# A change to a kernel

A Trainium2 kernel in Tile. Each change is traced through the code before it is run; then its result is given, and at the end why.

## The inputs

The reference program's inputs, by name, type and shape:

~~~text
x: float32 [3125, 64]
src: int32 [100000]
dst: int32 [100000]
edge_attr_64: float32 [100000, 64]
edge_type_8: int32 [100000]
edge_weight: float32 [100000]
L0_gnn_W0: float32 [64, 64]
L0_gnn_b0: float32 [64]
L0_gnn_a0: float32 [1, 128]
L0_gnn_ab0: float32 [1]
L0_gnn_W1: float32 [64, 64]
L0_gnn_b1: float32 [64]
L0_gnn_a1: float32 [1, 128]
L0_gnn_ab1: float32 [1]
L0_gnn_W2: float32 [64, 64]
L0_gnn_b2: float32 [64]
L0_gnn_a2: float32 [1, 128]
L0_gnn_ab2: float32 [1]
L1_gnn_u: float32 [16, 64]
L1_gnn_W1a: float32 [128, 128]
L1_gnn_b1a: float32 [128]
L1_gnn_W1b: float32 [128, 64]
L1_gnn_b1b: float32 [64]
L1_gnn_W2a: float32 [192, 128]
L1_gnn_b2a: float32 [128]
L1_gnn_W2b: float32 [128, 64]
L1_gnn_b2b: float32 [64]
L2_gnn_weight: float32 [8, 64, 64]
L2_gnn_self_loop_w: float32 [64, 64]
L3_gnn_W1p: float32 [128, 64]
L3_gnn_b1p: float32 [128]
L3_gnn_W1n: float32 [128, 64]
L3_gnn_b1n: float32 [128]
L3_gnn_W2p: float32 [64, 128]
L3_gnn_b2p: float32 [64]
L3_gnn_W2n: float32 [64, 128]
L3_gnn_b2n: float32 [64]
~~~

## The kernel

This version passes the check below. Parts that the changes do not touch are left out, as marked.

~~~python
from contextlib import ExitStack
import concourse.bass as bass
import concourse.tile as tile
from concourse import mybir
from concourse.bass import ds
from concourse.masks import make_identity
from concourse._compat import with_exitstack
F32 = mybir.dt.float32
BF = mybir.dt.bfloat16
F16 = mybir.dt.float16
I32 = mybir.dt.int32
U16 = mybir.dt.uint16
AF = mybir.ActivationFunctionType
OP = mybir.AluOpType
AX = mybir.AxisListType
PSUM = bass.MemoryType.PSUM
DRAM = bass.MemoryType.DRAM
N, D, E, R, H = 3125, 64, 100000, 8, 128
P = 128
T = 25
NP = T * P
EP, EC = 125, 800
W, NT = 8, 3
NW = (N + W - 1) // W
CAP = NT * P
G = 4
KEYS = T * W
BLK = 32
# ... lines 29 to 34 stand in the diff
DW = 64
NPAIR = NP * NP
NA = NPAIR + E
SPAN = 64
NQ1, NQ2 = 16, 2
SC1 = 450
# ... lines 41 to 46 stand in the diff
    return bass.IndirectOffsetOnAxis(ap=ap, axis=0)
def bc(a, *shape):
    return a.to_broadcast(list(shape))
def row_bc(v, n):
    return v.rearrange("(o f) -> o f", o=1).to_broadcast([P, n])
def col(v):
    return v.rearrange("(f o) -> f o", o=1)
def raise_flag(k, pool, x, p=P):
    nc = k.nc
    f = pool.tile([P, 1], F32, name="flg", tag="flg", bufs=2)
    nc.vector.tensor_reduce(f[:p], x, axis=AX.X, op=OP.max)
    nc.vector.tensor_tensor(k.flag[:p], k.flag[:p], f[:p], op=OP.max)
def pow2_scale(k, pool, pp, bound, name):
    nc = k.nc
    b = pool.tile([1, 1], F32, name=name + "_b")
    e = pool.tile([1, 1], I32, name=name + "_e")
    s = pool.tile([1, 2], I32, name=name + "_s")
    nc.vector.tensor_scalar(b, bound, 2.0**-60, 2.0**100, op0=OP.max, op1=OP.min)
    nc.vector.tensor_scalar(e, b.bitcast(I32), 0x7F800000, None, op0=OP.bitwise_and)
    nc.vector.tensor_scalar(s[:, 0:1], e, -1.0, float((254 + 13) << 23), op0=OP.mult, op1=OP.add)
    nc.vector.tensor_scalar(s[:, 1:2], e, float(13 << 23), None, op0=OP.subtract)
    ps = pp.tile([P, 512], F32, name="pt")
    nc.tensor.matmul(ps[:, :2], k.ones[0:1, :], s.bitcast(F32), start=True, stop=True)
    o = pool.tile([P, 2], F32, name=name)
    nc.vector.tensor_copy(o, ps[:, :2])
    return o
def all_max(k, pool, pp, x, name):
# ... lines 74 to 77 left out
    nc.vector.tensor_reduce(m, pt[:1, :P], axis=AX.X, op=OP.max)
    return m
def load_chunk(k, t, src, g, eng):
    nc = k.nc
    lo = g * GW
    n = min(GW, N - lo)
    full = n // P
    if full:
        eng.dma_start(t[:, :full, :], src[lo : lo + full * P, :].rearrange("(t p) f -> p t f", p=P))
    if n % P:
        nc.vector.memset(t[:, full, :], 0.0)
        eng.dma_start(t[: n % P, full, :], src[lo + full * P : lo + n, :])
def store_chunk(nc, dst, x, t0, n):
    lo = t0 * P
    m = min(n * P, N - lo)
    full = m // P
    if full:
        nc.sync.dma_start(dst[lo : lo + full * P, :].rearrange("(t p) f -> p t f", p=P), x[:, :full, :])
    if m % P:
        nc.sync.dma_start(dst[lo + full * P : lo + m, :], x[: m % P, full, :])
def transpose_chunk(k, pp, dst, src, nf, n):
    nc = k.nc
    for c0 in range(0, n, 4):
        c1 = min(n, c0 + 4)
        pt = pp.tile([P, 512], F32, name="pt")
        for j in range(c0, c1):
            nc.tensor.transpose(pt[:nf, (j - c0) * P : (j - c0 + 1) * P], src[:, j, :], k.ident)
        nc.scalar.copy(dst[:nf, c0 * P : c1 * P], pt[:nf, : (c1 - c0) * P])
def layer_norm(k, sp, x, y):
    nc = k.nc
    n = x.shape[1]
# ... lines 109 to 111 left out
    nc.vector.tensor_tensor(y, x, y, op=OP.add)
    nc.vector.tensor_reduce(m, y, axis=AX.X, op=OP.add)
    nc.vector.tensor_scalar(m, m, 1.0 / D, None, op0=OP.mult)
    nc.vector.tensor_tensor(y, y, bc(m.unsqueeze(2), P, n, D), op=OP.subtract)
    nc.scalar.activation(q, y, AF.Square)
    nc.vector.tensor_reduce(v, q, axis=AX.X, op=OP.add)
    nc.scalar.activation(v, v, AF.Sqrt, bias=k.eps, scale=1.0 / D)
    nc.vector.reciprocal(v, v)
    nc.vector.tensor_tensor(x, y, bc(v.unsqueeze(2), P, n, D), op=OP.mult)
def edge_slots(k, A, sp, pp):
    nc = k.nc
    XW = EC + CAP - BLK
    raw = {}
    for n, q in (("dst", nc.sync), ("src", nc.scalar), ("edge_type_8", nc.sync)):
        t = sp.tile([EP, XW], I32, name="raw_" + n)
        raw[n] = t
        nc.gpsimd.memset(t[96:EP, EC:], 4095 if n == "dst" else 0)
        q.dma_start(t[: EP - 1], view(A[n], 0, [[EC, EP - 1], [1, XW]]))
        q.dma_start(t[EP - 1 :, :EC], view(A[n], (EP - 1) * EC, [[EC, 1], [1, EC]]))
    dst, src, ty = raw["dst"], raw["src"], raw["edge_type_8"]
    nb = EC // BLK
    tau = sp.tile([EP, G * P], U16, name="tau")
    nc.vector.tensor_copy(tau, k.wrow[:EP])
    bf = sp.tile([EP, nb], F32, name="bf")
    bi = sp.tile([EP, nb], I32, name="bi")
    nc.vector.tensor_scalar(bi, dst[:, 0:EC:BLK], 3, None, op0=OP.logical_shift_right)
    nc.vector.tensor_copy(bf, bi)
    one = sp.tile([EP, 1], BF, name="one")
    nc.vector.memset(one, 1.0)
    ind = sp.tile([EP, nb, G * P], BF, name="ind")
    for j in range(nb):
        nc.vector.tensor_scalar(ind[:, j, :], tau, bf[:, j : j + 1], None, op0=OP.is_gt)
    pk = sp.tile([EP, XW], I32, name="pk")
    tb = sp.tile([EP, XW], I32, name="tb")
# ... lines 146 to 149 left out
    for q in range(5):
        (nc.sync, nc.scalar)[q % 2].dma_start(
            k.xt[q * 625 : (q + 1) * 625, :].rearrange("(p b) c -> p b c", b=nb),
            view(pk, q * 25 * pst, [[pst, 25], [BLK, nb], [1, CAP]]),
        )
    pc = pp.tile([P, 512], F32, name="pt")
    for g in range(G):
        for j in range(nb):
            nc.tensor.matmul(pc[:, g : g + 1], ind[:, j, g * P : (g + 1) * P], one, start=(j == 0), stop=(j == nb - 1))
    cnt = sp.tile([P, G], F32, name="blk")
    nc.vector.tensor_scalar(cnt, pc[:, :G], 1.0, 1.0, op0=OP.max, op1=OP.subtract)
    ci = sp.tile([P, G], I32, name="blki")
# ... lines 162 to 168 stand in the diff
        for g in range(G):
            nc.tensor.transpose(ps[:, g * P : (g + 1) * P], sl[:, g, b * P : (b + 1) * P].bitcast(F32), k.ident)
        nc.scalar.copy(xs[:, :, b].bitcast(F32), ps)
    F = G * P * NT
    xf = xs.rearrange("p w b -> p (w b)")
    t1 = sp.tile([P, F], I32, name="t1")
    t2 = sp.tile([P, F], I32, name="t2")
    t3 = sp.tile([P, F], I32, name="t3")
    inv = sp.tile([P, F], BF, name="inv")
    w3 = lambda a: a.rearrange("p (w b) -> p w b", b=NT)
    nc.vector.tensor_scalar(t3, xf, 127, None, op0=OP.bitwise_and)
    nc.scalar.copy(k.slf, t3)
# ... lines 181 to 184 left out
    nc.vector.tensor_tensor(w3(inv), w3(t2), bc(k.wrow.unsqueeze(2), P, G * P, NT), op=OP.not_equal)
    nc.vector.tensor_scalar(inv, inv, 255.0, None, op0=OP.mult)
    nc.vector.tensor_tensor(k.key, t1, inv, op=OP.max)
    nv = sp.tile([P, 1], F32, name="nv")
    nc.vector.tensor_reduce(nv, inv, axis=AX.X, op=OP.add)
    ps = pp.tile([P, 512], F32, name="pt")
    nc.tensor.matmul(ps[:, 0:1], k.ones128, nv, start=True, stop=True)
    nc.vector.tensor_scalar(nv, ps[:, 0:1], float(255 * (F * P - E)), None, op0=OP.not_equal)
    nc.vector.tensor_tensor(k.flag, k.flag, nv, op=OP.max)
    nc.vector.tensor_scalar(t2, xf, 16, 0x700, op0=OP.logical_shift_right, op1=OP.bitwise_and)
    t4 = sp.tile([P, F], U16, name="t4")
    nc.vector.tensor_scalar(t4, t2, 16256.0, None, op0=OP.add)
    for q, t in enumerate((k.slf, k.key, t4.bitcast(BF))):
        nc.scalar.dma_start(k.fields[q], t)
def slot_iotas(k, pool):
    nc = k.nc
    it = pool.tile([P, KEYS, 2], I32, name="it")
    k.ioa, k.iob = pool.tile([P, P, 2], BF, name="ioa"), pool.tile([P, KEYS, 2], BF, name="iob")
    nc.gpsimd.iota(it, pattern=[[1, KEYS], [0, 2]], base=0, channel_multiplier=0)
    nc.vector.tensor_copy(k.iob, it)
    nc.vector.tensor_copy(k.ioa, k.iob[:, :P, :])
def one_hots(k, ap, o, sl, key):
    nc = k.nc
    v = lambda t, n: bc(t[:, o : o + 6].rearrange("p (j u) -> p j u", u=2).unsqueeze(2), P, 3, n, 2)
    a = ap.tile([P, 3, P, 2], BF, name="oa")
    b = ap.tile([P, 3, KEYS, 2], BF, name="ob")
    nc.vector.tensor_tensor(a, v(sl, P), bc(k.ioa.unsqueeze(1), P, 3, P, 2), op=OP.is_equal)
    nc.vector.tensor_tensor(b, v(key, KEYS), bc(k.iob.unsqueeze(1), P, 3, KEYS, 2), op=OP.is_equal)
    return a, b, v
def window_products(k, ps, a, b):
    for t in range(6):
        k.nc.tensor.matmul(
            ps[:, t // 3].rearrange("p s d -> p (s d)"), a[:, t // 2, :, t % 2], b[:, t // 2, :, t % 2], start=(t % 3 == 0), stop=(t % 3 == 2)
        )
def pair_counts(k, C, ap, pp):
    nc = k.nc
    ng = (NW + 1) // 2
    for g in range(ng):
# ... lines 223 to 231 stand in the diff
    f = [a3.tile([P, G * P * NT], BF, name=f"fld{q}", bufs=1) for q in range(3)]
    for q in range(3):
        nc.scalar.dma_start(f[q], k.fields[q])
    slot_iotas(k, k.sidx)
    stage = None
    for g in range(ng):
        a, b, v = one_hots(k, ap, 6 * g, f[0], f[1])
        a4 = ap.tile([P, 3, P, 2], BF, name="oc")
        nc.vector.tensor_tensor(a4, a, v(f[2], P), op=OP.mult)
        ps = pp.tile([P, 2, T, W], F32, name="pc")
        window_products(k, ps, a4, b)
        gg = g % 8
        if gg == 0:
            stage = a3.tile([P, T, P], U16, name="stage")
        nc.scalar.copy(stage[:, :, 16 * gg : 16 * gg + 16].rearrange("p s (w d) -> p w s d", d=W), ps)
        if gg == 7 or g == ng - 1:
            if gg < 7:
                nc.vector.memset(stage[:, :, 16 * (gg + 1) :], 0)
            nc.sync.dma_start(k.td[g // 8], stage.rearrange("p s d -> p (s d)"))
        yield
def to_columns(k, sp, pp, v, pad, out):
    nc = k.nc
    nf = E // P
    nb = nf // P
# ... lines 256 to 262 stand in the diff
    nc.scalar.dma_start(t[rb : rb + 1, nb, :tl], v[nf * P :].rearrange("(r e) -> r e", r=1))
    f = t
    if not isf:
        f = sp.tile([P, nb + 1, P], F32, name="ec_f", bufs=2)
        nc.scalar.copy(f, t)
    for b0 in range(0, nb + 1, 4):
        w = min(4, nb + 1 - b0)
        ps = pp.tile([P, 512], F32, name="pt")
        for b in range(w):
            nc.tensor.transpose(ps[:, b * P : (b + 1) * P], f[:, b0 + b, :], k.ident)
        lo, hi = b0 * P, min(NTL, (b0 + w) * P)
        nc.scalar.copy(out[:, lo:hi], ps[:, : hi - lo])
def zero_chunk(i):
    return min(T - 1, ((i + 1) * N // NTL + 100) // P)
# ... lines 277 to 291 stand in the diff
    nc.vector.tensor_copy(k.w0, row)
    ps = pp.tile([P, 512], F32, name="pt")
    nc.tensor.matmul(ps[:, :NG], k.ones[0:1, :], row, start=True, stop=True)
# ... lines 295 to 314 stand in the diff
    nc.scalar.dma_start(k.dld, dl)
    nc.scalar.dma_start(k.wcd, wc.rearrange("p a b -> p (a b)"))
def pair_tables(k, A, sp, pp):
    nc = k.nc
    XW = EC + SPAN
    r = {}
    for n in ("src", "dst"):
        t = sp.tile([EP, XW], I32, name="pt_" + n)
        r[n] = t
        nc.gpsimd.memset(t[0:1, :SPAN], -1)
        nc.scalar.dma_start(t[0:1, SPAN:], view(A[n], 0, [[EC, 1], [1, EC]]))
        nc.scalar.dma_start(t[1:], view(A[n], EC - SPAN, [[EC, EP - 1], [1, XW]]))
    w = sp.tile([EP, EC], F32, name="pt_w")
    nc.scalar.dma_start(w, A["edge_weight"].rearrange("(p c) -> p c", p=EP))
    src, dst = r["src"], r["dst"]
    key = sp.tile([EP, XW], I32, name="pkey")
    k0 = sp.tile([EP, XW], U16, name="k0")
    k1 = sp.tile([EP, XW], U16, name="k1")
    nc.vector.tensor_scalar(key, dst, 15, 12, op0=OP.bitwise_and, op1=OP.logical_shift_left)
    nc.vector.tensor_tensor(key, key, src, op=OP.bitwise_or)
    nc.vector.tensor_scalar(key, key, 0xFFFF, None, op0=OP.bitwise_and)
    nc.vector.tensor_copy(k0, key)
    nc.vector.tensor_copy(k1[:, : XW - 1], k0[:, 1:])
    pr = pp.tile([EP, 2, 512], F32, name="pr", bufs=1)
    for d in range(1, SPAN + 1):
        eq = sp.tile([EP, EC], BF, name="eq", bufs=3)
        o = k0[:, SPAN - d : XW - d] if d % 2 == 0 else k1[:, SPAN - 1 - d : XW - 1 - d]
        nc.vector.tensor_tensor(eq, k0[:, SPAN:], o, op=OP.is_equal)
        for h in range(2):
            nc.tensor.matmul(pr[:, h, : EC // 2], k.identb[:EP, :EP], eq[:, h * 400 : (h + 1) * 400], start=(d == 1), stop=(d == SPAN))
    fl = sp.tile([EP, EC], F32, name="fl")
    nc.vector.tensor_tensor(fl, dst[:, SPAN:], dst[:, SPAN - 1 : XW - 1], op=OP.is_lt)
    raise_flag(k, sp, fl, EP)
    nc.vector.tensor_tensor(fl, dst[:, SPAN:], dst[:, :EC], op=OP.is_equal)
    raise_flag(k, sp, fl, EP)
    rec = sp.tile([EP, EC, 4], F32, name="rec_")
    rank = rec[:, :, 1]
# ... lines 352 to 358 stand in the diff
    nc.vector.scalar_tensor_tensor(rec[:, :, 0], sf, float(NP), df, op0=OP.mult, op1=OP.add)
    tri = sp.tile([EP, EC], I32, name="tri", tag="tri")
    trf = sp.tile([EP, EC], F32, name="trf")
    nc.gpsimd.iota(tri, pattern=[[1, EC]], base=NPAIR, channel_multiplier=EC)
# ... lines 363 to 374 stand in the diff
    nc.vector.tensor_scalar(m1, m1, 8.0, None, op0=OP.mult)
    sc = pow2_scale(k, sp, pp, m1, "wsc_")
    nc.vector.tensor_copy(k.wsc, sc)
    nc.scalar.activation(rec[:, :, 2], w, AF.Copy, scale=k.wsc[:EP, 0:1])
    t = sp.tile([EP, EC], I32, name="tri", tag="tri")
    s_, d_ = src[:, SPAN:], dst[:, SPAN:]
    parts = ((d_, OP.logical_shift_right, 7, P * NP), (s_, OP.bitwise_and, 127, NP), (s_, OP.logical_shift_right, 7, P), (d_, OP.bitwise_and, 127, 1))
    for a, (x, o0, c0, m) in enumerate(parts):
        nc.vector.tensor_scalar(t, x, c0, None, op0=o0)
        if a == 0:
            nc.vector.tensor_scalar(rec[:, :, 3], t, float(m), None, op0=OP.mult)
# ... lines 386 to 392 stand in the diff
        for q in range(0, nq, 8):
            m8 = sp.tile([EP, 8], F32, name="m8", bufs=2)
            nc.vector.max(m8, fl)
            n = min(8, nq - q)
# ... lines 397 to 418 stand in the diff
        av = sp.tile([P, step, 4], F16, name="av")
        nc.gpsimd.dma_start(ai[:, :n], k.aic[:, j0 : j0 + n])
        nc.gpsimd.dma_start(av[:, :n].rearrange("p c f -> p (c f)"), k.avc[:, 4 * j0 : 4 * (j0 + n)])
        for j in range(n):
            e = min(P, E - (j0 + j) * P)
            i = nc.gpsimd.indirect_dma_start(out=k.ad, out_offset=at(ai[:e, j : j + 1]), in_=av[:e, j, :], in_offset=None).ins
            z0 = k.zero_upto(zero_chunk(j0 + j - 1)) if k.scat else 0
            z1 = k.zero_upto(zero_chunk(j0 + j))
            tc.declare_no_dep(i, group="zero", keep=k.zeros[z0:z1], reason="its chunks are zero by then")
            if k.scat:
                tc.declare_no_dep(i, group="scat", reason="the pairs are distinct")
            tc.add_to_no_dep_group("scat", i)
            k.scat.append(i)
def shared_pairs(k, ap):
    nc, tc = k.nc, k.tc
    first = True
    for rk, nq in ((1, NQ1), (2, NQ2)):
        t = lambda n, s, d: ap.tile(s, d, name=f"{n}{rk}")
        pos, val = t("pos", [EP, nq], F32), t("val", [EP, nq], F32)
        ii, g = t("ii", [EP, nq], I32), t("g", [EP, nq, 4], F32)
        nc.vector.tensor_scalar(val, k.dpos[rk], 0.5, None, op0=OP.is_gt)
        nc.vector.tensor_scalar(pos, k.dpos[rk], 1.0, 0.0, op0=OP.subtract, op1=OP.max)
        nc.vector.tensor_scalar(ii, pos, k.base[:, 1:2], None, op0=OP.add)
        for c in range(nq):
            nc.gpsimd.indirect_dma_start(out=g[:, c, :], out_offset=None, in_=k.rec, in_offset=at(ii[:, c : c + 1]))
        if rk == 2:
            ti, tv, t2, tq = t("ti", [EP, nq], I32), t("tv", [EP, nq], U16), t("t2", [EP, nq], U16), t("tq", [EP, nq], F32)
            nc.vector.tensor_copy(ti, g[:, :, 3])
            tf = k.td.rearrange("b p (c o) -> (b p c) o", o=1)
            for c in range(nq):
                nc.gpsimd.indirect_dma_start(out=tv[:, c : c + 1], out_offset=None, in_=tf, in_offset=at(ti[:, c : c + 1]))
# ... lines 450 to 453 left out
        tri, trf, m, ix = t("tri", [EP, nq], I32), t("trf", [EP, nq], F32), t("m", [EP, nq], F32), t("ix", [EP, nq], I32)
        nc.gpsimd.iota(tri, pattern=[[1, nq]], base=NPAIR, channel_multiplier=EC)
        nc.vector.tensor_copy(trf, tri)
        nc.vector.tensor_tensor(m, g[:, :, 0], trf, op=OP.subtract)
        nc.vector.tensor_tensor(m, m, val, op=OP.mult)
        nc.vector.tensor_tensor(ix, m, trf, op=OP.add)
        a, b = t("a", [EP, nq, 4], F16), t("b", [EP, nq, 4], F16)
        for c in range(nq):
            i = nc.gpsimd.indirect_dma_start(out=a[:, c, :], out_offset=None, in_=k.ad, in_offset=at(ix[:, c : c + 1])).ins
            if first:
                for j in k.zeros + k.scat:
                    tc.add_manual_dep(i, j.name, mybir.DependencyInfo(mybir.DependencyClass.Sync, mybir.DependencyReason.DATA), reason="all pairs are written")
                first = False
        for s in range(2):
            q, y = t("q", [EP, nq], F32), t("y", [EP, nq], F32)
            nc.vector.tensor_tensor(q, a[:, :, 2 * s], a[:, :, 2 * s + 1], op=OP.add)
            nc.vector.tensor_scalar(y, g[:, :, 2], 1.0 - 2 * s, 0.0, op0=OP.mult, op1=OP.max)
            nc.vector.tensor_tensor(q, q, y, op=OP.add)
            nc.vector.tensor_copy(b[:, :, 2 * s], q)
            nc.vector.tensor_tensor(b[:, :, 2 * s + 1], q, b[:, :, 2 * s], op=OP.subtract)
        for c in range(nq):
            nc.gpsimd.indirect_dma_start(out=k.ad, out_offset=at(ix[:, c : c + 1]), in_=b[:, c, :], in_offset=None)
def gat_weights(k, pool, pp, A, l):
    nc = k.nc
    Wt, b, a, ab = (A[f"L0_gnn_{n}{l}"] for n in ("W", "b", "a", "ab"))
    wb = pool.tile([D, D + 1], F32, name="wb")
    av = pool.tile([D, D + 2], F32, name="gav")
# ... lines 481 to 483 left out
    nc.scalar.dma_start(av[:, D : D + 2], a.rearrange("o (s f) -> f (o s)", f=D))
    nc.scalar.dma_start(abt[D : D + 1, :], col(ab))
    nc.vector.tensor_copy(av[:, :D], k.ident[:D, :D])
    pw = pp.tile([P, 512], F32, name="pz")
    nc.tensor.matmul(pw[: D + 1, : D + 2], wb, av, start=True, stop=True)
    wa = pool.tile([D + 1, D + 2], F32, name=f"wa{l}")
    nc.vector.tensor_copy(wa, pw[: D + 1, : D + 2])
    nc.vector.tensor_tensor(wa[D : D + 1, D + 1 :], wa[D : D + 1, D + 1 :], abt[D : D + 1, :], op=OP.add)
    return wa
def project(k, sp, pp, wa, hc, g, Z, adr):
    nc = k.nc
    pz = pp.tile([P, 512], F32, name="pz")
    for c0 in range(0, GD, 2):
        c1 = min(GD, c0 + 2)
# ... lines 498 to 500 left out
        for j in range(c0, c1):
            nc.tensor.transpose(pt[:D, (j - c0) * P : (j - c0 + 1) * P], hc[:, j, :], k.ident)
        nc.scalar.copy(hT[:D, : (c1 - c0) * P], pt[:D, : (c1 - c0) * P])
        for j in range(c0, c1):
            nc.tensor.matmul(pz[:, j * 66 : (j + 1) * 66], hT[:, (j - c0) * P : (j - c0 + 1) * P], wa, start=True, stop=True)
    nc.scalar.copy(Z[:, g * GD : (g + 1) * GD, :], pz[:, : GD * 66].rearrange("p (t f) -> p t f", f=66))
    nc.sync.dma_start(adr[g : g + 1, :].rearrange("o (t p) -> p (o t)", p=P), Z[:, g * GD : (g + 1) * GD, D + 1])
def gat_layer(k, l, C, Z, adr, wp, sp, pa, pp, done):
# ... lines 509 to 511 left out
    nc.vector.tensor_reduce(mm[:, 0:1], Z[:, :, D], axis=AX.X, op=OP.max)
    nc.vector.tensor_reduce(mm[:, 1:2], Z[:, :, D], axis=AX.X, op=OP.min)
# ... lines 514 to 516 left out
    nc.vector.tensor_reduce(m1, pt[:2, :P], axis=AX.X, op=OP.max)
# ... lines 518 to 523 left out
    Ew, ks = t("Ew", [P, 2, T]), t("ks", [P, T])
    nc.scalar.activation(Ew[:, 0, :], Z[:, :, D], AF.Exp, bias=nM[:, 0:1])
    nc.scalar.activation(Ew[:, 1, :], Z[:, :, D], AF.Exp, bias=nM[:, 1:2], scale=0.01)
    nc.vector.tensor_scalar(ks, Z[:, :, D], STEEP, None, op0=OP.mult)
    x, u, F = t("tx", [P, T]), t("tu", [P, T]), t("F", [P, 2, T])
    nc.vector.tensor_scalar(x, Z[:, :, D + 1], M[:, 0:1], None, op0=OP.add)
    nc.vector.tensor_scalar(u, x, 0.01, None, op0=OP.mult)
    nc.vector.tensor_tensor(F[:, 0, :], x, u, op=OP.max)
    nc.vector.tensor_tensor(F[:, 1, :], u, F[:, 0, :], op=OP.subtract)
    nc.vector.tensor_tensor(F[:, 0, :], x, F[:, 0, :], op=OP.subtract)
    nc.scalar.activation(F, F, AF.Exp)
    nc.vector.tensor_scalar(M[:, 1:2], M[:, 1:2], M[:, 0:1], 80.0, op0=OP.add, op1=OP.is_gt)
    nc.vector.tensor_tensor(k.flag, k.flag, M[:, 1:2], op=OP.max)
    Gt = t("Gt", [P, T, 2, 196], BF)
    nc.vector.memset(Z[:, :, D], 1.0)
    if l == 0:
        nc.vector.memset(Gt[:, :, :, 195], 1.0)
    for c in range(0, T, GD):
        for b in range(2):
            f = sp.tile([P, GD, 65], F32, name="q", tag="q")
            g = Gt[:, c : c + GD, b, :195].rearrange("p t (c f) -> p t c f", f=65)
            nc.vector.tensor_tensor(f, Z[:, c : c + GD, :65], bc(Ew[:, b, c : c + GD].unsqueeze(2), P, GD, 65), op=OP.mult)
            nc.scalar.copy(g[:, :, 0, :], f)
            nc.vector.tensor_tensor(f, f, g[:, :, 0, :], op=OP.subtract)
            nc.scalar.copy(g[:, :, 1, :], f)
# ... lines 549 to 577 stand in the diff
        ivb = bc(iv.unsqueeze(2), P, GD, D)
        if l < 2:
            nc.vector.scalar_tensor_tensor(h, r[:, :, :D], 0.0, ivb, op0=OP.max, op1=OP.mult)
# ... lines 581 to 587 stand in the diff
        w1t = wp.tile([D + 1, H], F32, name="w1t")
        nc.sync.dma_start(w1t[:D, :], A["L1_gnn_W1a"][:D, :])
# ... lines 590 to 599 stand in the diff
                def done(g, h, l=l, Zn=Zn):
                    project(k, sp, pp, wa[l + 1], h, g, Zn, k.adr[l + 1])
            else:
                Zn = None
                def done(g, h):
                    xc = sp.tile([P, GD, D], F32, name="q", tag="q")
                    load_chunk(k, xc, A["x"], g, nc.sync)
                    m = sp.tile([P, GD], F32, name="ln_m", bufs=1)
                    v = sp.tile([P, GD], F32, name="ln_v", bufs=1)
                    q = sp.tile([P, GD, D], F32, name="r", tag="r", bufs=1)
                    nc.vector.tensor_tensor(h, xc, h, op=OP.add)
                    nc.vector.tensor_reduce(m, h, axis=AX.X, op=OP.add)
                    nc.vector.tensor_scalar(m, m, 1.0 / D, None, op0=OP.mult)
                    nc.vector.tensor_tensor(h, h, bc(m.unsqueeze(2), P, GD, D), op=OP.subtract)
                    nc.vector.tensor_tensor(q, h, h, op=OP.mult)
                    nc.vector.tensor_reduce(v, q, axis=AX.X, op=OP.add)
                    nc.scalar.activation(v, v, AF.Sqrt, bias=k.eps, scale=1.0 / D)
                    nc.vector.reciprocal(v, v)
                    nc.vector.tensor_tensor(h, h, bc(v.unsqueeze(2), P, GD, D), op=OP.mult)
                    nc.sync.dma_start(k.x1d[g * GW : (g + 1) * GW, :].rearrange("(t p) f -> p t f", p=P), h)
                    for c0 in range(0, GD, 2):
                        c1 = min(GD, c0 + 2)
# ... lines 622 to 624 left out
                        for j in range(c0, c1):
                            nc.tensor.transpose(pt[:D, (j - c0) * P : (j - c0 + 1) * P], h[:, j, :], k.ident)
                        nc.scalar.copy(hT[:D, : (c1 - c0) * P], pt[:D, : (c1 - c0) * P])
                        pz = pp.tile([P, 512], F32, name="pz")
                        for j in range(c0, c1):
                            nc.tensor.matmul(pz[:, (j - c0) * H : (j - c0 + 1) * H], hT[:, (j - c0) * P : (j - c0 + 1) * P], w1t, start=True, stop=True)
                        y = sp.tile([P, 2, H], F32, name="q", tag="q")
                        nc.scalar.copy(y[:, : c1 - c0], pz[:, : (c1 - c0) * H].rearrange("p (t f) -> p t f", f=H))
                        lo = g * GW + c0 * P
                        nc.sync.dma_start(k.t1[lo : lo + (c1 - c0) * P, :].rearrange("(t p) f -> p t f", p=P), y[:, : c1 - c0])
            gat_layer(k, l, C, Z, k.adr[l], wp, sp, pa, pp, done)
            Z = Zn
def edge_net(k, A, acc, accd, sp, pp, beside):
    nc, tc = k.nc, k.tc
    nc.vector.memset(acc, 0.0)
    nc.vector.memset(accd, 0.0)
    w1e = sp.tile([D, H], F32, name="w1e", bufs=1)
    dl = sp.tile([P, NG * UE], F32, name="dlr", bufs=1)
    wc = sp.tile([P, 2, NTL], F32, name="wcr", bufs=1)
    srcc = sp.tile([P, NTL], I32, name="srcc", bufs=1)
    nc.scalar.dma_start(srcc, k.srcd)
    nc.sync.dma_start(w1e, A["L1_gnn_W1a"][D:, :])
    nc.sync.dma_start(dl, k.dld)
    nc.sync.dma_start(wc.rearrange("p a b -> p (a b)"), k.wcd)
    adds = []
    for g in range(NG):
        n = min(UE, NTL - g * UE)
        lo = g * UE * P
        ne = min(n * P, E - lo)
        et = sp.tile([D, UE * P], F32, name="et")
        if ne < n * P:
            nc.vector.memset(et[:, ne : n * P], 0.0)
        nc.sync.dma_start(et[:, :ne], A["edge_attr_t"][:, lo : lo + ne])
        gs = sp.tile([P, UE, H], F32, name="gs", bufs=4)
        for u in range(n):
            nc.gpsimd.indirect_dma_start(out=gs[:, u, :], out_offset=None, in_=k.t1, in_offset=at(srcc[:, g * UE + u : g * UE + u + 1]))
        oh = sp.tile([P, UE, DW], F32, name="oh")
        nc.vector.tensor_tensor(oh[:, :n], bc(dl[:, g * UE : g * UE + n].unsqueeze(2), P, n, DW), bc(k.iof.unsqueeze(1), P, n, DW), op=OP.is_equal)
        po = pp.tile([P, DW], F32, name="po")
        pd = pp.tile([2, DW], F32, name="pd", bufs=1)
        for u in range(n):
            nc.tensor.matmul(pd, wc[:, :, g * UE + u], oh[:, u, :], start=(u == 0), stop=(u == n - 1))
        for c in range(0, n, 4):
            w = min(4, n - c)
            ps = pp.tile([P, 4, H], F32, name="ph")
# ... lines 670 to 678 left out
        if g < 4:
            w0 = load()
        else:
            with tc.issue_after(adds[g - 4]):
                w0 = load()
        a, d = acc[:, ds(w0, DW)], accd[:, ds(w0, DW)]
        nc.vector.tensor_tensor(d, d, pd, op=OP.add)
        adds.append(nc.vector.tensor_tensor(a, a, po, op=OP.add).ins)
# ... lines 687 to 690 left out
def inv_degrees(k, deg, sp, pp):
    nc = k.nc
    ps = pp.tile([P, T, 2], F32, name="ph", tag="ph")
# ... lines 694 to 702 left out
    nc.vector.tensor_tensor(k.dv, d, m, op=OP.mult)
# ... lines 704 to 760 left out
def node_net(k, acc, x, Ys, x2T, sp, pp):
# ... lines 762 to 764 left out
    nc.vector.tensor_scalar(inv, k.cnt, 1.0, None, op0=OP.max)
    nc.vector.reciprocal(inv, inv)
    nc.vector.tensor_scalar(has, k.cnt, 0.0, None, op0=OP.is_gt)
    for g in range(NCH):
        t0 = g * GD
        xc = x[:, t0 : t0 + GD, :]
        b3 = lambda a: bc(a[:, t0 : t0 + GD].unsqueeze(2), P, GD, D)
        ps = pp.tile([P, 512], F32, name="pz")
# ... lines 773 to 777 left out
        nc.vector.tensor_tensor(hb, bc(k.b1b.unsqueeze(1), P, GD, D), b3(has), op=OP.mult)
# ... lines 779 to 783 left out
        for c0, c1 in ((0, 512), (512, GW)):
# ... lines 785 to 787 left out
        ps = pp.tile([P, 512], F32, name="pz")
# ... lines 789 to 795 left out
            py = pp.tile([P, 512], F32, name="py")
# ... lines 797 to 801 left out
def rel_conv(k, x, Ys, x2T, sp, pp):
    nc = k.nc
    for c in range(0, T, 4):
# ... lines 805 to 808 left out
        ps = pp.tile([P, 512], F32, name="pr")
# ... lines 810 to 829 left out
def signed_convs(k, x, out, wp, sp, pa, pp):
    nc = k.nc
    CW = 1536
    adm = k.ad[:NPAIR, :].rearrange("(s p d) f -> s p d f", p=P, d=NP)
# ... lines 834 to 838 left out
    def conv(tb, sc, finish):
# ... lines 840 to 843 left out
        for d0 in range(0, NP, CW):
            w = min(CW, NP - d0)
            nch = (w + 511) // 512
            acc = [[pa.tile([P, 512], F32, name=f"ac{c}{s}") for s in range(2)] for c in range(nch)]
            for s in range(T):
                a = sp.tile([P, CW, 4], F16, name="at", bufs=6)
                (nc.sync, nc.scalar)[s % 2].dma_start(a[:, :w], adm[s, :, d0 : d0 + w, :])
                for c in range(nch):
                    cw = min(512, w - c * 512)
                    for sg in range(2):
                        for hl in range(2):
                            nc.tensor.matmul(acc[c][sg][:, :cw], Y[:, s, sg, :], a[:, c * 512 : c * 512 + cw, 2 * sg + hl], start=(s == 0 and hl == 0), stop=(s == T - 1 and hl == 1))
            for c in range(nch):
# ... lines 857 to 859 left out
                for sg in range(2):
                    ag = sp.tile([P, 512], F32, name=f"ag{sg}")
                    nc.scalar.copy(ag[:, :cw], acc[c][sg][:, :cw])
# ... lines 863 to 865 left out
                nc.vector.tensor_tensor(b[:, :n], po[:, :n], tb[:, t0 : t0 + n], op=OP.add)
# ... lines 867 to 879 left out
    def first(t0, n, b):
# ... lines 881 to 885 left out
        nc.scalar.activation(hT[:, : n * P], ph[:, : n * P], AF.Relu, bias=k.sb1)
        py = pp.tile([P, 4, 2, D], F32, name="po")
# ... lines 888 to 891 left out
    conv(tb1, sc1, first)
    mx = wp.tile([P, 2], F32, name="smx")
    flat = tb2.rearrange("p t s f -> p (t s f)")
    nc.vector.tensor_reduce(mx[:, 0:1], flat, axis=AX.X, op=OP.max)
    nc.vector.tensor_reduce(mx[:, 1:2], flat, axis=AX.X, op=OP.min)
# ... lines 897 to 901 left out
    def second(t0, n, b):
        y = sp.tile([P, 4, D], F32, name="sy")[:, :n]
        nc.vector.tensor_tensor(y, b[:, :n, 0, :], b[:, :n, 1, :], op=OP.subtract)
        nc.vector.tensor_tensor(y, y, bc(k.sb2.unsqueeze(1), P, n, D), op=OP.add)
# ... lines 906 to 910 left out
def gnn_kernel(ctx, tc, A, out):
    nc = tc.nc
    k = Ctx()
    k.nc, k.tc = nc, tc
    k.scat = []
    cp = ctx.enter_context(tc.tile_pool(name="cp", bufs=1))
    dp = ctx.enter_context(tc.tile_pool(name="dp", bufs=1, space=DRAM))
    c = lambda n, s, d=F32: cp.tile(s, d, name=n)
    dd = lambda n, s, d=F32: dp.tile(s, d, name=n)
    k.ad, k.rec = dd("ad", [NA, 4], F16), dd("rec", [E, 4])
    k.xt, k.fields = dd("xt", [E // BLK, CAP], I32), dd("fields", [3, P, G * P * NT], BF)
    k.td = dd("td", [T, P, T * P], U16)
    k.aid, k.aic, k.avc = dd("aid", [E]), dd("aic", [P, NTL], I32), dd("avc", [P, NTL * 4], F16)
    k.srcd = dd("srcd", [P, NTL], I32)
    k.dld, k.wcd = dd("dld", [P, NG * UE]), dd("wcd", [P, 2 * NTL])
    k.adr = [dd(f"adr{l}", [NCH, GW]) for l in range(3)]
    k.x1d, k.t1 = dd("x1d", [NP, D]), dd("t1", [NP, H])
    k.ident, k.ones, k.eps, k.flag = c("ident", [P, P]), c("ones", [2, P]), c("eps", [P, 1]), c("flag", [P, 1])
    make_identity(nc, k.ident)
    nc.vector.memset(k.ones, 1.0)
    nc.vector.memset(k.eps, 1e-5)
    nc.vector.memset(k.flag, 0.0)
    k.w0, k.cnt, k.dv = c("w0", [1, NG], I32), c("cnt", [P, T]), c("dv", [P, 2, T])
# ... lines 934 to 972 stand in the diff
            Ys = l1.tile([P, T, R, P], F16, name="Ys")
            x2T = l1.tile([D, NP], F32, name="x2T")
            with tc.tile_pool(name="l2", bufs=1) as l2:
                acc = l2.tile([P, NP + DW], F32, name="acc")
                accd = l2.tile([2, NP + DW], F32, name="accd")
                with tc.tile_pool(name="n0", bufs=3) as sp, tc.tile_pool(name="n1", bufs=2, space=PSUM) as pp:
                    with tc.tile_pool(name="t0", bufs=3) as ap, tc.tile_pool(name="t2", bufs=2) as a3, tc.tile_pool(name="t1", bufs=2, space=PSUM) as tp:
                        k.sidx = l2
                        edge_net(k, A, acc, accd, sp, pp, relation_counts(k, ap, a3, tp))
                    nc.sync.dma_start(x, k.x1d.rearrange("(t p) f -> p t f", p=P))
                    inv_degrees(k, accd, sp, pp)
                with tc.tile_pool(name="w0", bufs=1) as sp, tc.tile_pool(name="w1", bufs=2, space=PSUM) as pp:
                    later_weights(k, A, lp, sp, pp)
                with tc.tile_pool(name="q0", bufs=2) as sp, tc.tile_pool(name="q1", bufs=2, space=PSUM) as pp:
                    node_net(k, acc, x, Ys, x2T, sp, pp)
            with tc.tile_pool(name="s0", bufs=2, side=other) as sp:
                scatter_pairs(k, sp, SC1, NTL)
                with tc.tile_pool(name="s1", bufs=1, side=other) as ap:
                    shared_pairs(k, ap)
            with tc.tile_pool(name="r0", bufs=2) as sp, tc.tile_pool(name="r1", bufs=2, space=PSUM) as pp:
                rel_conv(k, x, Ys, x2T, sp, pp)
        with tc.tile_pool(name="c0", bufs=1) as wp, tc.tile_pool(name="c1", bufs=2) as sp, tc.tile_pool(name="ca", bufs=1, space=PSUM) as pa, tc.tile_pool(name="cq", bufs=1, space=PSUM) as pp:
            signed_convs(k, x, out, wp, sp, pa, pp)
_OUTS = [((N, D), "float32")]
def kernel(**inputs):
# ... lines 998 to 1004 left out
    def put(name, a):
        a = _np.ascontiguousarray(a)
        arrays[f"in_{name}_dram"] = a
        args[name] = nc.dram_tensor(f"in_{name}_dram", a.shape, _mybir.dt.from_np(a.dtype), kind="ExternalInput").ap()
    for name, v in inputs.items():
        put(name, v)
    put("edge_attr_t", _np.asarray(inputs["edge_attr_64"]).T)
    o = nc.dram_tensor("out_0_dram", (N, D), F32, kind="ExternalOutput").ap()
# ... lines 1013 to 1016 left out
~~~

## The check

Each version is built for the chip and then run in the instruction-level simulator with its race detector on. The run must end, and the outputs must be finite and agree with the reference within bounds. A version can fail by a data race, a semaphore race, a deadlock, NaN or inf, wrong values, a read of memory that it has not written, or a refusal by the build. The simulator fills memory that was never written with NaN and refuses most reads of bytes that still belong to an earlier tile. Tile gives a tile its slot at its first write; tiles of one tag take their slots in the order in which the code first writes them, while other ready work may be reordered; a deadlock over slots is found when the kernel is built.

## Change 1, to the kernel above

~~~diff
--- before.py
+++ after.py
@@ -29,6 +29,8 @@
 GD = 5
 GW = GD * P
 NCH = T // GD
+CN = -(-N // 64) * 64
+CW = [min(GW, CN - g * GW) for g in range(NCH)]
 NTL = (E + P - 1) // P
 UE = 8
 NG = (NTL + UE - 1) // UE
@@ -41,6 +43,29 @@
 STEEP = 2.0**60
 class Ctx:
     pass
+class Arena:
+    def __init__(self, flat):
+        self.flat, self.at, self.slots = flat, 0, {}
+    def tile(self, shape, dtype, name=None, tag=None, bufs=1):
+        tag = tag or name
+        size = mybir.dt.size(dtype)
+        for d in shape[1:]:
+            size *= d
+        if tag not in self.slots:
+            room = -(-size // 64) * 64
+            self.slots[tag] = [[self.at + i * room for i in range(bufs)], 0, room]
+            self.at += bufs * room
+            assert self.at <= 2 * self.flat.shape[1], (name, self.at, self.flat.shape)
+        offs, n, room = self.slots[tag]
+        assert size <= room, (name, size, room)
+        self.slots[tag][1] = n + 1
+        o = offs[n % len(offs)]
+        ap = self.flat[: shape[0], o // 2 : (o + size) // 2].bitcast(dtype)
+        if len(shape) == 3:
+            ap = ap.rearrange("p (a b) -> p a b", b=shape[2])
+        elif len(shape) == 4:
+            ap = ap.rearrange("p (a b c) -> p a b c", b=shape[2], c=shape[3])
+        return ap
 def view(ap, off, dims):
     return bass.AP(tensor=ap.tensor, offset=ap.offset + off, ap=dims)
 def at(ap):
@@ -162,7 +187,7 @@
     nc.vector.tensor_copy(ci, cnt)
     sl = sp.tile([P, G, CAP], I32, name="sl")
     for g in range(G):
-        nc.gpsimd.indirect_dma_start(out=sl[:, g, :], out_offset=None, in_=k.xt, in_offset=at(ci[:, g : g + 1]))
+        k.slots_read = nc.gpsimd.indirect_dma_start(out=sl[:, g, :], out_offset=None, in_=k.xt, in_offset=at(ci[:, g : g + 1])).ins
     xs = sp.tile([P, G * P, NT], I32, name="xs")
     for b in range(NT):
         ps = pp.tile([P, 512], F32, name="pt")
@@ -223,9 +248,10 @@
         a, b, _ = one_hots(k, ap, 6 * g, k.slf, k.key)
         ps = pp.tile([P, 2, T, W], F32, name="pc")
         window_products(k, ps, a, b)
-        nc.scalar.copy(C[:, :, 2 * W * g : 2 * W * (g + 1)].rearrange("p s (w d) -> p w s d", d=W), ps)
-    if 2 * W * ng < NP:
-        nc.vector.memset(C[:, :, 2 * W * ng :], 0.0)
+        h, o = divmod(2 * W * g, GW)
+        nc.scalar.copy(C[h][:, :, o : o + 2 * W].rearrange("p s (w d) -> p w s d", d=W), ps)
+    if 2 * W * ng < CN:
+        nc.vector.memset(C[-1][:, :, 2 * W * ng - (NCH - 1) * GW :], 0.0)
 def relation_counts(k, ap, a3, pp):
     nc = k.nc
     ng = (NW + 1) // 2
@@ -256,7 +282,7 @@
     rb = nf - nb * P
     tl = E - nf * P
     isf = v.dtype == F32
-    t = sp.tile([P, nb + 1, P], v.dtype, name="ec_f" if isf else "ec_i", bufs=2)
+    t = sp.tile([P, nb + 1, P], v.dtype, name="ec_f" if isf else "ec_i", bufs=2 if isf else 1)
     nc.gpsimd.memset(t[:, nb, :], pad)
     nc.scalar.dma_start(t[:, :nb, :], v[: nb * P * P].rearrange("(b r e) -> r b e", b=nb, r=P))
     nc.scalar.dma_start(t[:rb, nb, :], v[nb * P * P : nf * P].rearrange("(r e) -> r e", e=P))
@@ -277,15 +303,21 @@
 def edge_columns(k, A, sp, pp):
     nc = k.nc
     tl = E - (E // P) * P
-    dl = sp.tile([P, NG * UE], F32, name="dl")
+    dl = sp.tile([P, NG * UE], F32, name="dl", tag="trf")
     nc.vector.memset(dl[:, NTL:], 4095.0)
     wc = sp.tile([P, 2, NTL], F32, name="wc")
-    srcc = sp.tile([P, NTL], I32, name="srcc_")
+    srcc = sp.tile([P, NTL], I32, name="srcc_", tag="pt_src")
     to_columns(k, sp, pp, A["src"], 0, srcc)
     to_columns(k, sp, pp, A["dst"], 4095, dl)
     to_columns(k, sp, pp, A["edge_weight"], 0.0, wc[:, 0, :])
-    bad = sp.tile([P, NTL], F32, name="bad")
-    nc.vector.tensor_tensor(bad, dl[:, :NTL], k.lim[:, :NTL], op=OP.is_gt)
+    lim = sp.tile([P, NTL], F32, name="wabs", tag="df")
+    c0 = 0
+    for i in range(1, NTL + 1):
+        if i == NTL or k.limc[i] != k.limc[c0]:
+            nc.gpsimd.memset(lim[:, c0:i], k.limc[c0])
+            c0 = i
+    bad = sp.tile([P, NTL], F32, name="bad", tag="fl")
+    nc.vector.tensor_tensor(bad, dl[:, :NTL], lim, op=OP.is_gt)
     raise_flag(k, sp, bad[:, : NTL - 1])
     row = sp.tile([1, NG], F32, name="row")
     nc.vector.tensor_copy(row, dl[0:1, 0:NTL:UE])
@@ -295,20 +327,20 @@
     v = dl.rearrange("p (g u) -> p g u", u=UE)
     nc.vector.tensor_tensor(v, v, bc(ps[:, :NG].unsqueeze(2), P, NG, UE), op=OP.subtract)
     for lim, op in ((DW - 0.5, OP.is_gt), (-0.5, OP.is_lt)):
-        bad = sp.tile([P, NTL], F32, name="bad")
+        bad = sp.tile([P, NTL], F32, name="bad", tag="fl")
         nc.vector.tensor_scalar(bad, dl[:, :NTL], lim, None, op0=op)
         raise_flag(k, sp, bad[:, : NTL - 1])
         raise_flag(k, sp, bad[:tl, NTL - 1 :], tl)
     nc.vector.tensor_scalar(wc[:, 1, :], wc[:, 0, :], -1.0, 0.0, op0=OP.mult, op1=OP.max)
     nc.vector.tensor_scalar(wc[:, 0, :], wc[:, 0, :], 0.0, None, op0=OP.max)
-    av = sp.tile([P, NTL, 4], F16, name="av_")
+    av = sp.tile([P, NTL, 4], F16, name="av_", tag="rec_")
     for s in range(2):
-        wa = sp.tile([P, NTL], F32, name="wabs")
+        wa = sp.tile([P, NTL], F32, name="wabs", tag="df")
         nc.scalar.activation(wa, wc[:, s, :], AF.Copy, scale=k.wsc[:, 0:1])
         nc.scalar.copy(av[:, :, 2 * s], wa)
         nc.vector.tensor_tensor(av[:, :, 2 * s + 1], wa, av[:, :, 2 * s], op=OP.subtract)
     nc.scalar.dma_start(k.avc, av.rearrange("p c f -> p (c f)"))
-    aic = sp.tile([P, NTL], I32, name="aic_")
+    aic = sp.tile([P, NTL], I32, name="aic_", tag="pt_dst")
     to_columns(k, sp, pp, k.aid, 0.0, aic)
     nc.scalar.dma_start(k.aic, aic)
     nc.scalar.dma_start(k.srcd, srcc)
@@ -352,7 +384,7 @@
     nc.scalar.copy(rank.rearrange("p (h c) -> p h c", h=2), pr[:, :, : EC // 2])
     nc.vector.tensor_scalar(fl, rank, 2.5, None, op0=OP.is_gt)
     raise_flag(k, sp, fl, EP)
-    sf = sp.tile([EP, EC], F32, name="sf")
+    sf = sp.tile([EP, EC], F32, name="sf", tag="pkey")
     df = sp.tile([EP, EC], F32, name="df")
     nc.scalar.copy(sf, src[:, SPAN:])
     nc.scalar.copy(df, dst[:, SPAN:])
@@ -363,12 +395,12 @@
     nc.scalar.copy(trf, tri)
     nc.gpsimd.tensor_tensor(fl, rec[:, :, 0], trf, op=OP.subtract)
     nc.vector.scalar_tensor_tensor(fl, rank, 0.0, fl, op0=OP.is_equal, op1=OP.mult)
-    ai = sp.tile([EP, EC], F32, name="ai_")
+    ai = sp.tile([EP, EC], F32, name="ai_", tag="df")
     nc.vector.tensor_tensor(ai, fl, trf, op=OP.add)
     nc.scalar.dma_start(k.aid.rearrange("(p c) -> p c", p=EP), ai)
     mx = sp.tile([P, 1], F32, name="wmx")
     nc.vector.memset(mx, 0.0)
-    wa = sp.tile([EP, EC], F32, name="wabs")
+    wa = sp.tile([EP, EC], F32, name="wabs", tag="df")
     nc.scalar.activation(wa, w, AF.Abs)
     nc.vector.tensor_reduce(mx[:EP], wa, axis=AX.X, op=OP.max)
     m1 = all_max(k, sp, pp, mx, "wm1")
@@ -386,7 +418,7 @@
         else:
             nc.vector.scalar_tensor_tensor(rec[:, :, 3], t, float(m), rec[:, :, 3], op0=OP.mult, op1=OP.add)
     nc.scalar.dma_start(k.rec.rearrange("(p c) f -> p c f", p=EP), rec)
-    io = sp.tile([EP, EC], F32, name="io")
+    io = sp.tile([EP, EC], F32, name="io", tag="pkey")
     nc.vector.tensor_scalar(io, trf, k.base[:, 0:1], None, op0=OP.subtract)
     for rk, nq in ((1, NQ1), (2, NQ2)):
         nc.vector.scalar_tensor_tensor(fl, rank, float(rk), io, op0=OP.is_equal, op1=OP.mult)
@@ -397,22 +429,23 @@
             nc.vector.tensor_copy(k.dpos[rk][:, q : q + n], m8[:, :n])
             nc.vector.scalar_tensor_tensor(fl, fl, m8[:, n - 1 : n], fl, op0=OP.is_lt, op1=OP.mult)
         raise_flag(k, sp, fl, EP)
-def zero_pairs(k, z):
+def zero_pairs(k, after):
     nc, tc = k.nc, k.tc
-    nc.gpsimd.memset(z, 0.0)
-    q = z.shape[1]
-    own = k.ad[NPAIR:, :].rearrange("(p c) f -> p (c f)", p=EP)
-    put = [nc.sync.dma_start(own[:, i : i + q], z[:EP]).ins for i in range(0, EC * 4, q)]
+    own = k.ad[NPAIR:, :].rearrange("(p r c) f -> p r (c f)", p=EP, c=100)
+    put = [nc.sync.dma_start(own, bc(k.zt[:EP, :400].unsqueeze(1), EP, EC // 100, 400)).ins]
+    tc.add_manual_dep(put[0], after.name, mybir.DependencyInfo(mybir.DependencyClass.Sync, mybir.DependencyReason.DATA), reason="the slots come first")
+    adm = k.ad[:NPAIR, :].rearrange("(s p d) f -> p s (d f)", p=P, d=NP)
     for c in range(T):
-        put.append(nc.sync.dma_start(k.ad[:NPAIR, :].rearrange("(s p d) f -> p s d f", p=P, d=NP)[:, :, c * P : (c + 1) * P, :], bc(z[:, : P * 4].rearrange("p (d f) -> p d f", f=4).unsqueeze(1), P, T, P, 4)).ins)
+        lo = c * P * 4
+        for h0, h1 in ((0, 13), (13, T)):
+            put.append(nc.sync.dma_start(adm[:, h0:h1, lo : lo + P * 4], bc(k.zt.unsqueeze(1), P, h1 - h0, P * 4)).ins)
     for i in put:
         tc.add_to_no_dep_group("zero", i)
-    n = len(put) - T
     k.zeros = put
-    k.zero_upto = lambda c: n + c + 1
+    k.zero_upto = lambda c: 1 + 2 * (c + 1)
 def scatter_pairs(k, sp, c0, c1):
     nc, tc = k.nc, k.tc
-    step = 100
+    step = 80
     for j0 in range(c0, c1, step):
         n = min(step, c1 - j0)
         ai = sp.tile([P, step], I32, name="ai")
@@ -549,29 +582,34 @@
             nc.vector.tensor_tensor(g[:, :, 2, :], f, g[:, :, 1, :], op=OP.subtract)
     n = 196 if l == 0 else 195
     for g in range(NCH):
+        w = CW[g]
         ad = sp.tile([P, GW], F32, name="ad")
         nc.sync.dma_start(ad, bc(adr[g : g + 1, :], P, GW))
         acc = [pa.tile([P, 2, 196], F32, name=f"acc{j}") for j in range(GD)]
         for s in range(T):
-            Cs = C[:, s, g * GW : (g + 1) * GW]
-            ib = sp.tile([P, GW], BF, name="ib")
-            cb = sp.tile([P, GW], BF, name="cb")
-            nc.scalar.activation(ib, ad, AF.Sigmoid, bias=ks[:, s : s + 1], scale=STEEP)
+            Cs = C[g][:, s, :]
+            ib = sp.tile([P, GW], BF, name="ib", bufs=4)[:, :w]
+            cb = sp.tile([P, GW], BF, name="cb", bufs=3)[:, :w]
+            nc.scalar.activation(ib, ad[:, :w], AF.Sigmoid, bias=ks[:, s : s + 1], scale=STEEP)
             nc.vector.tensor_tensor(ib, ib, Cs, op=OP.mult)
             nc.vector.tensor_tensor(cb, Cs, ib, op=OP.subtract)
             for j in range(GD):
+                m = min(P, w - j * P)
                 for b, y in ((0, ib), (1, cb)):
-                    nc.tensor.matmul(acc[j][:, b, :n], y[:, j * P : (j + 1) * P], Gt[:, s, b, :n], start=(s == 0 and b == 0), stop=(s == T - 1 and b == 1))
-        h = sp.tile([P, GD, D], F32, name="h")
+                    nc.tensor.matmul(acc[j][:m, b, :n], y[:, j * P : j * P + m], Gt[:, s, b, :n], start=(s == 0 and b == 0), stop=(s == T - 1 and b == 1))
+        h = sp.tile([P, GD, D], F32, name="h", bufs=1)
         r = sp.tile([P, GD, 65], F32, name="r", bufs=1)
         for j in range(GD):
             d = g * GD + j
+            m = min(P, w - j * P)
             q = sp.tile([P, 2, 195], F32, name="q", tag="q")
+            if m < P:
+                nc.vector.memset(r[m:, j], 0.0)
             if l == 0:
-                nc.vector.tensor_reduce(k.cnt[:, d : d + 1], acc[j][:, :, 195], axis=AX.X, op=OP.add)
+                nc.vector.tensor_reduce(k.cnt[:m, d : d + 1], acc[j][:m, :, 195], axis=AX.X, op=OP.add)
             for b in range(2):
-                nc.scalar.activation(q[:, b], acc[j][:, b, :195], AF.Copy, scale=F[:, b, d : d + 1])
-            nc.vector.tensor_reduce(r[:, j], q.rearrange("p b (c f) -> p f b c", f=65), axis=AX.XY, op=OP.add)
+                nc.scalar.activation(q[:m, b], acc[j][:m, b, :195], AF.Copy, scale=F[:m, b, d : d + 1])
+            nc.vector.tensor_reduce(r[:m, j], q[:m].rearrange("p b (c f) -> p f b c", f=65), axis=AX.XY, op=OP.add)
         iv = sp.tile([P, GD], F32, name="iv")
         nc.vector.scalar_tensor_tensor(iv, r[:, :, 64], 0.0, r[:, :, 64], op0=OP.is_equal, op1=OP.add)
         nc.vector.reciprocal(iv, iv)
@@ -581,7 +619,7 @@
         else:
             nc.vector.tensor_tensor(h, r[:, :, :D], ivb, op=OP.mult)
         done(g, h)
-def attention(k, A, C):
+def attention(k, A, C, st):
     nc, tc = k.nc, k.tc
     with tc.tile_pool(name="gw", bufs=1) as wp, tc.tile_pool(name="gs", bufs=2) as sp, tc.tile_pool(name="ga", bufs=1, space=PSUM) as pa, tc.tile_pool(name="gp", bufs=1, space=PSUM) as pp:
         wa = [gat_weights(k, wp, pp, A, l) for l in range(3)]
@@ -590,10 +628,10 @@
         nc.sync.dma_start(w1t[D : D + 1, :], A["L1_gnn_b1a"].rearrange("(o f) -> o f", o=1))
         Z = wp.tile([P, T, 66], F32, name="Z")
         for g in range(NCH):
-            xc = sp.tile([P, GD, D], F32, name="h")
+            xc = sp.tile([P, GD, D], F32, name="h", bufs=1)
             load_chunk(k, xc, A["x"], g, nc.sync)
             project(k, sp, pp, wa[0], xc, g, Z, k.adr[0])
-        scatter_pairs(k, sp, 0, SC1)
+        scatter_pairs(k, st, 0, SC1)
         for l in range(3):
             if l < 2:
                 Zn = wp.tile([P, T, 66], F32, name="Z")
@@ -934,39 +972,36 @@
     k.dpos = {1: c("dpos1", [EP, NQ1]), 2: c("dpos2", [EP, NQ2])}
     k.wsc, k.base, k.iof = c("wsc", [P, 2]), c("base", [EP, 2]), c("iof", [P, DW])
     other = "left" if tc.default_side == "right" else "right"
-    with ExitStack() as fs:
-        fp = fs.enter_context(tc.tile_pool(name="f0", bufs=1, side=other))
-        k.slf, k.key = fp.tile([P, G * P * NT], BF, name="slf"), fp.tile([P, G * P * NT], BF, name="key")
-        with tc.tile_pool(name="e0", bufs=1) as sp, tc.tile_pool(name="e1", bufs=2, space=PSUM) as pp:
+    k.zt = c("zt", [P, 4 * P], F16)
+    nc.gpsimd.memset(k.zt, 0.0)
+    k.limc = [((zero_chunk(i) + 1) * P - 0.5) for i in range(NTL)]
+    with tc.tile_pool(name="cc", bufs=1) as cc, tc.tile_pool(name="st", bufs=2, side=other) as st:
+        call = cc.tile([P, T * CN], BF, name="C")
+        C = [call[:, T * g * GW : T * (g * GW + CW[g])].rearrange("p (s d) -> p s d", s=T) for g in range(NCH)]
+        cut = 44832
+        with tc.tile_pool(name="f0", bufs=1, side=other) as fp, tc.tile_pool(name="e1", bufs=2, space=PSUM) as pp:
+            k.slf, k.key = fp.tile([P, G * P * NT], BF, name="slf"), fp.tile([P, G * P * NT], BF, name="key")
+            sp = Arena(call[:, :cut])
             k.wrow = sp.tile([P, G * P], I32, name="wrow")
-            k.identb = sp.tile([P, P], BF, name="identb")
+            k.identb = cp.tile([P, P], BF, name="identb")
             k.ones128 = sp.tile([P, P], F32, name="ones128")
-            slot_iotas(k, fp)
             bi = sp.tile([EP, 2], I32, name="bi2")
             nc.gpsimd.iota(k.wrow, pattern=[[1, G * P]], base=0, channel_multiplier=0)
+            slot_iotas(k, fp)
             nc.gpsimd.iota(bi[:, 0:1], pattern=[[0, 1]], base=NPAIR - 1, channel_multiplier=EC)
             nc.gpsimd.iota(bi[:, 1:2], pattern=[[0, 1]], base=0, channel_multiplier=EC)
             nc.vector.tensor_copy(k.iof, k.iob[:, :DW, 0])
             nc.vector.tensor_copy(k.base, bi)
             nc.vector.tensor_copy(k.identb, k.ident)
             nc.vector.memset(k.ones128, 1.0)
-            k.lim = sp.tile([P, NTL], F32, name="lim")
-            c0 = 0
-            for i in range(1, NTL + 1):
-                if i == NTL or zero_chunk(i) != zero_chunk(c0):
-                    nc.gpsimd.memset(k.lim[:, c0:i], (zero_chunk(c0) + 1) * P - 0.5)
-                    c0 = i
             edge_slots(k, A, sp, pp)
-            zt = fp.tile([P, 640], F16, name="zt")
-            zero_pairs(k, zt)
+            sp = Arena(call[:, cut:])
+            zero_pairs(k, k.slots_read)
             pair_tables(k, A, sp, pp)
-            edge_columns(k, A, sp, pp)
-        with tc.tile_pool(name="cc", bufs=1) as cc:
-            C = cc.tile([P, T, NP], BF, name="C")
-            with tc.tile_pool(name="b0", bufs=3) as ap, tc.tile_pool(name="b1", bufs=3, space=PSUM) as pp:
-                pair_counts(k, C, ap, pp)
-            fs.close()
-            attention(k, A, C)
+            edge_columns(k, A, sp, pp); print(sp.at)
+            with tc.tile_pool(name="b0", bufs=3) as ap, tc.tile_pool(name="b1", bufs=3, space=PSUM) as p3:
+                pair_counts(k, C, ap, p3)
+        attention(k, A, C, st)
     with tc.tile_pool(name="l0", bufs=1) as lp:
         x = lp.tile([P, T, D], F32, name="x")
         with tc.tile_pool(name="l1", bufs=1) as l1:
~~~

### Trace

1. Hunks in order.
   - Constants `CN`, `CW`.
   - Class `Arena`, which hands out byte ranges of one flat bf16 tile.
   - `edge_slots` keeps the last slot gather as `k.slots_read`.
   - `pair_counts` writes a list of five views `C[h]`.
   - `to_columns` gives `ec_i` one buffer.
   - `edge_columns` and `pair_tables` reuse tags (`trf`, `pt_src`, `pt_dst`, `df`, `fl`, `rec_`, `pkey`); `k.lim` becomes a local `lim`.
   - `zero_pairs` uses `k.zt`, one "own" DMA and two DMAs per chunk; `scatter_pairs` uses step 80.
   - `gat_layer` works on widths `w` and `m`, with new `bufs` for `ib`, `cb`, `h`.
   - `attention` takes pool `st`.
   - `gnn_kernel` allocates `call`, moves `identb` and `zt` into `cp`, and nests the pools.

2. Sizes. 3125 rounds up to 49*64, so `CN` = 3136 and `CW` = [640, 640, 640, 640, 576]. `call` has 25*3136 = 78400 elements, 156800 bytes. View 0 is elements 0 to 16000; view 4 is 64000 to 64000+14400 = 78400. In `pair_counts`, `NW` = 391 and `ng` = 196. At g=0, (h, o) = (0, 0); at g=40, (1, 0); at g=195, 3120 gives (4, 560), ending at 576. 640 is a multiple of 16, so no write straddles two views. The guard 3136 < 3136 is false, and every element is written. The local `CW = 1536` in `signed_convs` only shadows the global.

3. Does the first arena fit its 2*44832 = 89664 bytes?
   - `wrow`, `ones128`, `bi2`: 2048+512+64 = 2624.
   - Three raws of 1152*4: 13824, running 16448.
   - `tau` 1024, `bf` 128, `bi` 128, `one` 64: 17792.
   - `ind` 25600: 43392. `pk`, `tb` 9216: 52608. `blk`, `blki` 128: 52736.
   - `sl`, `xs` 12288: 65024. `t1` to `t3` 18432: 83456.
   - `inv` 3072, `nv` 64, `t4` 3072: 89664.

   The printed tiles use it exactly, and the assertion is `<=`. Lines 146 to 149 and 181 to 184 are left out; the exact match suggests they allocate nothing.

4. Second arena: 33568 elements, 67136 bytes.
   - `pt_src`, `pt_dst` 6912, `pt_w` 3200, `pkey` 3456, `k0`, `k1` 3456: 17024.
   - `eq` 4800, `fl` 3200, `flg` 128, `rec_` 12800: 37952.
   - `df`, `tri`, `trf` 9600: 47552.
   - `wmx` and the four `wsc_` tiles 320, `m8` 128: 48000.
   - `wc` 6272, `ec_i` 3584, `ec_f` 7168, `row` 448: 65472.

   About 1.6 KB remains for the left-out lines of `all_max`. Reused tags shrink: `dl` 3136 into 3200, `srcc` and `aic` 3128 into 3456, `av` 6256 into 12800.

5. Does any reused range lose live data? `sf` takes `pkey` after `nc.vector.tensor_copy(k0, key)`; `io` takes it after `rec[:, :, 0]` has consumed `sf`. `ai` takes `df` after the same consumer, and `wabs` overwrites `ai` after its DMA to `k.aid`. `lim` is read by the `is_gt` before `wabs` is written again. `dl` replaces `trf` after `io` has read it. All these are ranges of one tile, whose accesses Tile tracks, so the overwrites follow the reads. `pair_counts` likewise overwrites the arenas behind their readers and takes its own inputs from `fp`.

6. PSUM while `e1` and `b1` are both open: `pt` two banks, `pr` 4096 bytes in two, `pc` 2*25*8*4 = 1600 bytes in one bank, three times. Seven of eight.

7. SBUF in `attention`, relative to the passing code: `C` -3200, `zt` +1024, `identb` +256, `h` -1280, `ib` +2560, `cb` +1280, scatter tiles about -500. The net is roughly +150 bytes. The absolute total hangs on left-out tiles such as `hT` and cannot be formed; a build refusal stays a small possibility.

8. `zero_pairs`: is an index beyond its list used? `put` holds 1 + 2*25 = 51 entries, and `zero_upto(24)` = 1+50 = 51. Chunk 24 covers 12288 to 12800, the end of the row. The own part is 125 by 8 by 400, the whole 800*4 per partition. `add_manual_dep(put[0], after.name)` has the same direction as `shared_pairs`, where the later instruction comes first. `zt` is memset before any DMA reads it. In `scatter_pairs`, five batches of 80 and one of 50 make 450. Nothing is lost.

9. `h` with one slot: `xc` is loaded, read by `project`, then written for the next g; later, `h` is consumed in `done(g, h)` before the next group's `h`. Uses follow code order with no wait back to a later instruction, so no cycle.

10. `gat_layer`, first and middle groups: w=640, m=128 for every j, as before. Last group: w=576, and at j=4, m = min(128, 576-512) = 64. Matmuls write `acc[4][:64]`; `ib` and `cb` columns 512 to 576 exist. `q[:64]` is written and read on the same rows. What of `r[64:, 4]`, read whole by `iv` and `h`? `nc.vector.memset(r[m:, j], 0.0)` covers it; then `iv` is (0==0)+0 = 1 and `h` is 0. That closes.

11. The other full-height product of this loop is `k.cnt`. Formerly `k.cnt[:, d : d + 1]` filled all 128 partitions for d = 0 to 24. Now the write is `k.cnt[:m, d : d + 1]`; at d = 24 it reaches partitions 0 to 63 only. Who writes `k.cnt[64:128, 24]`? `k.cnt` is made by `c("cnt", [P, T])` with no memset beside it, although `ones`, `eps` and `flag` have theirs. No printed line, and no added line, writes those 64 words; the old code left nothing for a hidden memset to do.

12. Who reads them? `node_net` has `nc.vector.tensor_scalar(inv, k.cnt, 1.0, None, op0=OP.max)` and `nc.vector.tensor_scalar(has, k.cnt, 0.0, None, op0=OP.is_gt)`, both over the whole [P, T]. `inv` and `has` span all columns, and `b3(has)` passes column 24 on to `hb` in the last chunk. These are padding nodes 3136 to 3199, absent from the output, but the read itself touches never-written bytes, which hold NaN. If the max kept a NaN, it could also spread: `Ys` has all 128 partitions, and a matmul contracts over partitions, where NaN times a zero count is still NaN.

13. Remaining places. `k.ones128` and `k.wrow` have printed uses only in `edge_slots`; `identb` moved to `cp` and is copied from `ident` before `pair_tables`. `print(sp.at)` acts only while the kernel is being built. `st` opens before `fp` on the same side and closes after it.

14. Ranking. The unwritten half-column of `k.cnt` is met on every schedule, in `node_net`, after attention has run normally. SBUF space in `attention` is only a residual doubt. The forecast is a failure by reading never-written memory; the same event may be reported as NaN.

Verdict before the run: it reads memory that it has not written, or goes out of bounds (chance of passing: 7 in 100).

### Result

The version read memory that it had not written, or went out of bounds.

~~~text
RuntimeError: Attempt to read data for sbuf tensor cnt_88 (id: 11) accessed memory that's partially uninitialized
~~~

## Trying a fix

Steps 11 and 12 found this: the message's `cnt_88` is `k.cnt`, and "partially uninitialized" fits its unwritten partitions 64 to 127 of column 24. A repair can supply zeros there; clearing the tile where it is created covers the remainder for any width.

~~~diff
--- before.py
+++ after.py
@@ -970,4 +970,5 @@
     nc.vector.memset(k.flag, 0.0)
     k.w0, k.cnt, k.dv = c("w0", [1, NG], I32), c("cnt", [P, T]), c("dv", [P, 2, T])
+    nc.vector.memset(k.cnt, 0.0)
     k.dpos = {1: c("dpos1", [EP, NQ1]), 2: c("dpos2", [EP, NQ2])}
     k.wsc, k.base, k.iof = c("wsc", [P, 2]), c("base", [EP, 2]), c("iof", [P, DW])
~~~

The memset writes all 128 by 25 words before layer 0 overwrites the counted ones, so `node_net` reads zeros for nodes 3136 to 3199: `inv` becomes 1 and `has` 0. No space is added, because `k.cnt` already exists, and both writers are Vector instructions that Tile orders. The remaining risk is a second fault after `node_net`, in `shared_pairs` or the convolutions, or wrong values; the reused ranges and the zero groups look sound, so passing is likely. Chance of passing: 85 in 100.

The patched version passed the check.

The run confirms that with `nc.vector.memset(k.cnt, 0.0)` the check passes, though the patched version was not run on a chip. This cures the fault: zeros stand in the rows that the cut loop skips. It gives up no part of the change; outside the skipped rows, layer 0 overwrites every word that the memset clears. The leftover `print(sp.at)` could go too, and no run tested the other hunks alone.

## Why change 1 failed

The deciding rule is the check's own: the simulator fills never-written memory with NaN, and a version can fail by reading it, as here in `node_net`. Before the change, the full-height reduce into `k.cnt[:, d : d + 1]` wrote every row of each column, so the full-height reads in `node_net` needed no clear beforehand.

On a chip the words would hold leftover bits; whether NaN bits there could spread to real rows was not run.

The trace in hindsight. Steps 11 and 12 decided it. Recounts agree: 89664 bytes in the first arena, 65472 of 67136 counted in the second, seven PSUM banks, 51 zeroing DMAs.

Steps 3 and 4 leaned on left-out lines for the arena totals, and step 7 left the `attention` total open; the failing run got past the build, so those space doubts were settled there, and the patched version adds no tile. Step 12's spread of NaN through `Ys` stays open: the failing run stopped at the read, and the patched version has zeros there.

To carry over. When a loop's last tile is cut to fewer partitions, list every tile that the loop used to fill at full height and check that the cut rows are still written before any read that covers them; here `r` got its memset and `k.cnt` did not.
